# A change to a kernel

A Trainium2 kernel in raw Bass. Each change is traced through the code before it is run; then its result is given, and at the end why.

## The inputs

From the reference program:

~~~python
kernel_name = 'mk_lm_tower_d1_tok_ids768_r4_3e7bb3'
~~~

The reference program's inputs, by name, type and shape:

~~~text
x: int32 [64, 128]
fside_BSS_adj_cooc: float32 [64, 128, 128]
itok_BS_1_30519: int32 [64, 128]
fside_BSS_adj_het: float32 [64, 128, 128]
itok_BS_0_30521: int32 [64, 128]
fside_BSS_adj_isg: float32 [64, 128, 128]
itok_BS_1_30520: int32 [64, 128]
L0_tok_word_emb: float32 [30522, 192]
L0_tok_pos_emb: float32 [128, 192]
L0_tok_W_cooc: float32 [16, 192]
L0_tok_b_cooc: float32 [16]
L0_tok_W_het: float32 [16, 192]
L0_tok_b_het: float32 [16]
L0_tok_W_isg: float32 [16, 192]
L0_tok_b_isg: float32 [16]
L0_tok_W_proj: float32 [192, 240]
L0_tok_b_proj: float32 [192]
L0_tok_ln_gamma: float32 [192]
L0_tok_ln_beta: float32 [192]
L0_attn_w1: float32 [16, 3]
L0_attn_b1: float32 [16]
L0_attn_w2: float32 [16, 16]
L0_attn_b2: float32 [16]
L0_attn_w3: float32 [192, 16]
L0_attn_b3: float32 [192]
L0_attn_freq: float32 [16]
L0_attn_deltas_abs: float32 [192]
L0_attn_bias: float32 [192]
L0_ffn_Wr: float32 [8, 192]
L0_ffn_Wi: float32 [8, 768, 192]
L0_ffn_bi: float32 [8, 768]
L0_ffn_Wo: float32 [8, 192, 768]
L0_ffn_bo: float32 [8, 192]
~~~

## The kernel

This version passes the check below. Parts that the changes do not touch are left out, as marked.

~~~python
from contextlib import ExitStack
import concourse.bass as bass
from concourse import mybir
B, S, D = 64, 128, 192
V = 30522
GRAPHS, GD = 3, 16
E, F = 8, 768
D0 = 128
D1 = D - D0
PG = D1 + GRAPHS * GD
Q = 4
NQ = B // Q
FC = F // 128
WI, WO = 2 * F, FC * D
WE = WI + WO
UP, DOWN = WI + FC, WO + D
BLOB = UP + DOWN
XROW = 2 * D + 4
TS = 256
NT = (2 * B * S + E * (TS - 1)) // TS
NC = NT * TS // 128
CC = 8
NCH = D // CC
RING = 4
KG = GRAPHS * Q
QG = 4
GRP = QG * Q
NG = NQ // QG
XR = D // D1
HC = D // 2
PIECES = ((0, 8), (8, 24), (32, 32))
GROUPS = ((0, 32), (32, 32))
HALF = B // 2
W3 = 3
WB = 2
ROUNDS = -(-NT // WB)
FIRST = 3
AHEAD = 5
RX = 6
RY = 4
TG = 16
TB = B // TG
PICKS = 2 * TB
ID_0 = float((127 + 7 - B) * S)
NFFT = 2 * S
EPS_TOK, EPS_LN = 1e-12, 1e-5
TWO_PI = 6.283185307179586
# ... lines 48 to 50 left out
MAGIC = 12582912.0
SPARE = 2 * TS
LATE = 8
def tower(nc, t, out):
    fp32, bf16, i32, u32 = mybir.dt.float32, mybir.dt.bfloat16, mybir.dt.int32, mybir.dt.uint32
    ALU, ACT, AX = mybir.AluOpType, mybir.ActivationFunctionType, mybir.AxisListType
    ctx = ExitStack()
    with ctx:
        def sb(name, shape, dt=fp32):
            return ctx.enter_context(nc.sbuf_tensor(name, shape, dt))
        def sem(name):
            return ctx.enter_context(nc.semaphore(name))
        def repeat(ap, at, n):
            dims = [list(d) for d in ap.ap]
            dims.insert(at, [0, n])
            return bass.AP(tensor=ap.tensor, offset=ap.offset, ap=dims)
        def reverse(ap):
            dims = [list(d) for d in ap.ap]
            step, n = dims[-1]
            dims[-1] = [-step, n]
            return bass.AP(tensor=ap.tensor, offset=ap.offset + step * (n - 1), ap=dims)
        def after(eng, semaphore, value):
            if not isinstance(value, int) or value > 0:
                eng.wait_ge(semaphore, value)
        def steps(eng, n, body, first=1, last=0):
            for it in range(first):
                body(it)
            with eng.Fori(first, n - last) as it:
                body(it)
            for it in range(n - last, n):
                body(it)
        out_rows = out[0:B * S, :].rearrange("(b s) d -> b s d", s=S)
        kpad_d = nc.dram_tensor("kpad_d", (D, NFFT), fp32).ap()
        xtab_d = nc.dram_tensor("xtab_d", (B * S, XROW // 2), fp32).ap()
        blob_d = nc.dram_tensor("blob_d", (E, 128, BLOB), fp32).ap()
        def parts(room):
            up_w, down_w = room[:, 0:UP], room[:, UP:BLOB]
            return (up_w[:, 0:WI // 2].bitcast(bf16), up_w[:, WI // 2:WI].bitcast(bf16), up_w[:, WI:UP],
                    down_w[:, 0:WO // 2].bitcast(bf16), down_w[:, WO // 2:WO].bitcast(bf16), down_w[:, WO:DOWN])
# ... lines 90 to 137 left out
        U = U_room[:, 0:D * B]
# ... lines 139 to 155 left out
        def carve(n):
            at[0] += n
            assert at[0] <= 2 * GRAPHS * Q * D
            return rt[:, at[0] - n:at[0]]
# ... lines 160 to 163 left out
        def of_group(room, g):
            first, n = GROUPS[g]
            return room[:, E * first:E * (first + n)].rearrange("p (e b) -> p e b", e=E)
# ... lines 167 to 186 left out
        def sums(i):
            return bank[5 + i // 2][:, (i % 2) * NC:(i % 2 + 1) * NC]
# ... lines 189 to 191 left out
        def carve_h(n):
            at_h[0] += n
            assert at_h[0] <= D * B
            return flat[:, at_h[0] - n:at_h[0]]
# ... lines 196 to 203 left out
        bank = [ctx.enter_context(nc.psum_tensor(f"bank{i}", [128, 512], fp32)) for i in range(8)]
# ... lines 205 to 219 left out
        pool_turn = sem("pool_turn")
        sp_turn = sem("sp_turn")
        summed = sem("summed")
        colsum = sem("colsum")
        cs_ready = sem("cs_ready")
        emb_t = sem("emb_t")
# ... lines 226 to 237 left out
        w_lo = sem("w_lo")
        w_out = sem("w_out")
        toep_in = [sem(f"toep_in{s}") for s in range(RING)]
        turned = sem("turned")
# ... lines 242 to 256 left out
        router_mean = sem("router_mean")
        router_ready = sem("router_ready")
        exp_done = sem("exp_done")
        wts_done = sem("wts_done")
        hot_ready = sem("hot_ready")
        ranks = sem("ranks")
        eid_done = sem("eid_done")
        hot_q_ready = sem("hot_q_ready")
        hot_s_ready = sem("hot_s_ready")
        hot_p_ready = sem("hot_p_ready")
        pick_used = sem("pick_used")
        table = sem("table")
        ids_done = sem("ids_done")
        wi_in = [sem(f"wi_in{w}") for w in range(WB)]
        wo_in = [sem(f"wo_in{w}") for w in range(WB)]
        xg_in = [sem(f"xg_in{x}") for x in range(RX)]
        x_hi = sem("x_hi")
        x_lo = sem("x_lo")
        xg_t = sem("xg_t")
        xgT_ready = sem("xgT_ready")
        up = sem("up")
        gelu = sem("gelu")
        hid = sem("hid")
        down = sem("down")
        biased = sem("biased")
        yo_ready = sem("yo_ready")
        scat = [[sem(f"scat{h}{a}") for a in range(2)] for h in range(2)]
        block = ctx.enter_context(nc.Block())
        N_LOADS = 17
        def landed_by(q):
            return 16 * (q // 2 + 1)
        def store_expert(eng, e):
            eng.wait_ge(w_lo, e + 1)
            eng.dma_start(blob_d[bass.ds(e, 1), :, :].rearrange("e p x -> p (e x)"), blob[:, :]).then_inc(w_out, 16)
        @block.sync
        def _(sp):
            n = [0]
            def load(dst, src):
                n[0] += 1
                sp.dma_start(dst, src).then_inc(loaded, 16)
            sp.dma_start(ids_i[:, :, :], t["ids"].rearrange("p (j b) -> p j b", j=1 + GRAPHS)).then_inc(ids_in, 16)
            load(cst[:, :], t["cst"])
            load(wp0[:, :], t["WpT"][0:D0, :])
            load(wp1[:, :], t["WpT"][D0:D0 + PG, :])
            load(pos[:, :], t["pos"])
            load(bproj[:, :], t["b_proj"].partition_broadcast(128))
            load(scale_shift[:, :], t["gamma_beta"].partition_broadcast(128))
            pitch = 2 * GRAPHS * 128
            for c, first, rows in ((0, 0, D0), (1, 128 - D1, D1)):
                own = bass.AP(tensor=wg, offset=first * pitch + c * GRAPHS * 128 + D1,
                              ap=[[pitch, rows], [128 + GD, GRAPHS], [1, GD]])
                load(own, t["WgT"][c * D0:c * D0 + rows, :].rearrange("d (j g) -> d j g", j=GRAPHS))
            load(gbias[D1:PG, :], t["gbias"])
            for h in range(2):
                e = slice(h * E, (h + 1) * E)
                load(wr[:, h, e], t["WrT"][0:D0, :])
                load(wr[h * D1:(h + 1) * D1, 2, e], t["WrT"][D0:D, :])
            load(filt[:, 0, 0:3], t["filt"][0:D0, :])
            load(filt[0:D1, 1, 0:3], t["filt"][D0:D, :])
            load(net[:, 0:19 + D], t["net"])
            load(net[0:3, 19 + D:35 + D + S], t["net_in"])
            assert n[0] == N_LOADS, n[0]
            def load_adj(i, p):
                for j in range(GRAPHS):
                    sp.dma_start(adj_s[:, p, j, :, :].rearrange("p r h -> p (r h)"),
                                 t["adj"][j][bass.ds(i * Q, Q), :, :].rearrange("b (c r) h -> (b c) (r h)", r=Q)).then_inc(adj_in[p], 16)
            def load_expert(e):
                sp.dma_start(wst[:, :], t["wsrc"][bass.ds(e, 1), :, :].rearrange("e p x -> p (e x)")).then_inc(w_in, 16)
                bi, bo = parts(blob)[2], parts(blob)[5]
                sp.dma_start(bi, t["bi"][bass.ds(e, 1), :, :].rearrange("e p x -> p (e x)")).then_inc(w_in, 16)
                sp.dma_start(bo,
                              t["bo"][bass.ds(e, 1), :, :].rearrange("e o x -> o (e x)").to_broadcast([128, D])).then_inc(w_in, 16)
            load_adj(0, 0)
            load_adj(1, 1)
            load_expert(0)
            with sp.Fori(0, NQ // 2 - 1) as it:
                for p in range(2):
                    sp.wait_ge(colsum, 2 * it + p + 1)
                    load_adj(2 * it + p + 2, p)
                sp.wait_ge(w_out, 16 * (it + 1))
                sp.sem_inc(sp_turn, 1)
                load_expert(it + 1)
            sp.wait_ge(kready, 2)
            sp.dma_start(kpad_d[0:D0, :], kT[:, 0, :]).then_inc(kpad_stored, 16)
            sp.dma_start(kpad_d[D0:D, :], kT[0:D1, 1, :]).then_inc(kpad_stored, 16)
            sp.wait_ge(kpad_stored, 32)
            def load_toep(c, s):
                src = bass.AP(tensor=kpad_d.tensor, offset=c * (CC * NFFT), ap=[[1, 128], [NFFT, CC], [1, 128]])
                sp.dma_start(toep[:, s, :, :], src).then_inc(toep_in[s], 16)
            sp.wait_ge(gvec, NQ)
            for s in range(RING):
                load_toep(s, s)
            store_expert(sp, E - 1)
            with sp.Fori(1, NCH // RING) as it:
                for s in range(RING):
                    sp.wait_ge(turned, it * RING + s + 1 - RING)
                    load_toep(it * RING + s, s)
            def store_rows(g):
                sp.dma_start(out_rows[bass.ds(g * GRP, GRP), :, :].rearrange("b s d -> s b d"),
                             Hs[:, bass.ds(g * GRP, GRP), :]).then_inc(h_out, 16)
            def store_inputs(g):
                sp.wait_ge(wts_done, g // 2 + 1)
                sp.sem_inc(sp_turn, 1)
                sp.wait_ge(ln_done, QG * (g + 1))
                sp.sem_inc(sp_turn, 1)
                sp.dma_start(xtab_d[bass.ds(g * (GRP * S), GRP * S), :].rearrange("(b s) x -> s b x", s=S),
                             xrow_f[:, bass.ds(g * GRP, GRP), :]).then_inc(xrow_out, 16)
            sp.wait_ge(cast_done, 1)
            sp.dma_start(out[B * S:B * S + SPARE, :].rearrange("(a p) d -> p a d", p=128),
                         repeat(zero_f[:, 0, :], 1, SPARE // 128)).then_inc(h_out, 16)
            sp.wait_ge(conv_read, NCH)
            for g in range(NG):
                store_rows(g)
            for g in range(NG):
                store_inputs(g)
            sp.wait_ge(w_out, 16 * E)
            sp.wait_ge(xrow_out, 16 * NG)
            sp.wait_ge(eid_done, 1)
            def expert(q):
                return sp.value_load(eid[0:1, bass.ds(q, 1)], min_val=0, max_val=E - 1)
            def load_up(e, w):
                sp.dma_start(wbuf[w][:, 0:UP], blob_d[bass.ds(e, 1), :, 0:UP].rearrange("e p x -> p (e x)")).then_inc(wi_in[w], 16)
            def load_down(e, w):
                sp.dma_start(wbuf[w][:, UP:BLOB], blob_d[bass.ds(e, 1), :, UP:BLOB].rearrange("e p x -> p (e x)")).then_inc(wo_in[w], 16)
            for w in range(WB):
                load_up(expert(w), w)
                load_down(expert(w), w)
            def reload_up(q, w):
                e, held = expert(q), expert(q - WB)
                sp.wait_ge(gelu, FC // 2 * (q - WB + 1))
                sp.sem_inc(sp_turn, 1)
                with sp.If(e != held):
                    load_up(e, w)
                with sp.Else():
                    sp.sem_inc(wi_in[w], 16)
            def reload_down(q, w):
                e, held = expert(q), expert(q - WB)
                sp.wait_ge(biased, q - WB + 1)
                sp.sem_inc(sp_turn, 1)
                with sp.If(e != held):
                    load_down(e, w)
                with sp.Else():
                    sp.sem_inc(wo_in[w], 16)
            def reload(it):
                for w in range(WB):
                    q = WB * it + w
                    if isinstance(q, int) and q >= NT:
                        break
                    reload_up(q, w)
                    if not (isinstance(q, int) and q == WB):
                        reload_down(q - 1, 1 - w)
            reload(1)
            with sp.Fori(2, ROUNDS - 1) as it:
                reload(it)
            reload(ROUNDS - 1)
            reload_down(NT - 1, (NT - 1) % WB)
            sp.wait_ge(h_out, 16 * (NG + 1))
            for h in range(2):
                for a in range(2):
                    sp.wait_ge(scat[h][a], landed_by(NT - 1 - (NT - 1 - a) % 2))
        @block.gpsimd
        def _(pool):
            def gathers(i):
                p = i % 2
                if i > 0:
                    pool.wait_ge(ev_in[1 - p][0], 16 * Q * ((i - 1) // 2 + 1))
                after(pool, emb_t, i - 1)
                for b in range(Q):
# ... lines 425 to 435 left out
            pool.wait_ge(ids_in, 16)
            for i in range(NQ):
                gathers(i)
            for c in range(D0 // CC, NCH):
# ... lines 440 to 442 left out
            def fetch(q):
                after(pool, hid, q - RX + 1)
                for h in range(2):
                    pool.indirect_dma_start(xg_f[:, q % RX, h, :], None, xtab_d,
                                            bass.IndirectOffsetOnAxis(ap=id_g[:, 2 * q + h:2 * q + h + 1], axis=0)).then_inc(xg_in[q % RX], 16)
            def add_rows(q):
                before = held[q] if q in held else landed_by(q - 1)
                for h in range(2):
                    if q > 1:
                        pool.wait_ge(scat[h][q % 2], landed_by(q - 2))
                    if q > 0:
                        pool.wait_ge(scat[h][(q - 1) % 2], before)
                        pool.sem_inc(pool_turn, 1)
                pool.wait_ge(yo_ready, q + 1)
                for h in range(2):
                    pool.indirect_dma_start(out, bass.IndirectOffsetOnAxis(ap=id_s[:, 2 * q + h:2 * q + h + 1], axis=0), yo[:, q % RY, h, :], None,
                                            compute_op=ALU.add).then_inc(scat[h][q % 2], 16)
            pool.wait_ge(xrow_out, 16 * NG)
            pool.wait_ge(w_out, 16 * E)
            pool.wait_ge(ids_done, 1)
            for q in range(FIRST):
# ... lines 464 to 476 left out
        def _(pe):
            mm = nc.tensor.matmul
            pe.wait_ge(loaded, 16 * N_LOADS)
            mm(bank[7][0:16, 0:128], w1T, net_z, start=True, stop=True).then_inc(filt_step, 1)
            nc.tensor.transpose(bank[1][:, 0:128], pos[:, 0:D0], cst[:, 0:128])
            nc.tensor.transpose(bank[1][0:D1, 128:256], pos[:, D0:D], cst[:, 0:128]).then_inc(pos_t, 1)
            pe.wait_ge(pos_ts, 1)
            mm(bank[2][:, 0:D], posT0[:, :], wp0[:, :], start=True, stop=False)
            mm(bank[2][:, 0:D], posT1[:, :], wp1[0:D1, :], start=False, stop=True).then_inc(pos_t, 1)
            pe.wait_ge(cast_done, 1)
            for r in range(XR):
# ... lines 488 to 490 left out
            def filter_layer(n):
                pe.wait_ge(filt_in, n)
                if n == 1:
                    mm(bank[7][0:16, 128:256], w2T, sinb[:, 3, :], start=True, stop=True).then_inc(filt_step, 1)
                else:
                    mm(bank[7][:, 256:384], w3T[:, 0:D0], sinb[:, 4, :], start=True, stop=True)
                    mm(bank[7][0:D1, 384:512], w3T[:, D0:D], sinb[:, 4, :], start=True, stop=True).then_inc(filt_step, 1)
                    pe.wait_ge(kready, 2)
            def column_means(i, p):
                pe.wait_ge(summed, i + 1)
                after(pe, cs_ready, i)
                for j in range(GRAPHS):
                    k = p * KG + j * Q
                    last = mm(bank[0][:, k:k + Q], adj_s[:, p, j, 0, :], mean_w[:, :], start=True, stop=True)
                last.then_inc(colsum, 1)
            def turn_embeddings(it, i, p):
                after(pe, xt_ready, i)
                pe.wait_ge(emb_in[p], 16 * Q * (it + 1))
                for b in range(Q):
                    nc.tensor.transpose(bank[1][:, b * 128:(b + 1) * 128], emb_g[:, p, b, 0:D0], ident[:, :])
                    last = nc.tensor.transpose(bank[2][0:D1, b * 128:(b + 1) * 128], emb_g[:, p, b, D0:D], ident[:, :])
                last.then_inc(emb_t, 1)
            def graph_vectors(it, i, p):
                pe.wait_ge(cs_ready, i + 1)
                after(pe, gfeat_ready, i)
                for j in range(GRAPHS):
                    pe.wait_ge(ev_in[p][j], 16 * Q * (it + 1))
                    for b in range(Q):
                        k = j * Q + b
                        mm(bank[3][:, k:k + 1], ev_g[:, p, j, b, 0:D0], cs[:, p, k:k + 1], start=True, stop=True)
                        last = mm(bank[3][:, 16 + k:17 + k], ev_g[:, p, j, b, D - 128:D], cs[:, p, k:k + 1], start=True, stop=True)
                last.then_inc(gvec, 1)
            def graph_features(i):
                pe.wait_ge(gt_ready, i + 1)
                for j in range(GRAPHS):
                    for c in range(2):
                        last = mm(bank[3][:, 256:256 + Q], wg[:, c, j, :], gt_s[:, c, j * Q:(j + 1) * Q],
                                  start=j == 0 and c == 0, stop=j == GRAPHS - 1 and c == 1)
                last.then_inc(gfeat, 1)
            def project(i, p):
                after(pe, proj_read, i - 1)
                pe.wait_ge(gfeat_ready, i + 1)
                for b in range(Q):
                    ps = bank[4 + 2 * p + b // 2][:, (b % 2) * D:(b % 2 + 1) * D]
                    mm(ps, xt0[:, p, b * 128:(b + 1) * 128], wp0[:, :], start=True, stop=False)
                    last = mm(ps, xt1[0:PG, p, b * 128:(b + 1) * 128], wp1[:, :], start=False, stop=True)
                last.then_inc(proj, 1)
            def pair(it):
                for p in range(2):
                    i = 2 * it + p
                    opening = isinstance(it, int) and it == 0
                    turn_embeddings(it, i, p)
                    if not (isinstance(i, int) and i == NQ - 1):
                        column_means(i + 1, 1 - p)
                    graph_vectors(it, i, p)
                    graph_features(i)
                    if opening and p == 1:
                        filter_layer(2)
                    project(i, p)
                    if opening and p == 0:
                        filter_layer(1)
            column_means(0, 0)
            steps(pe, NQ // 2, pair, last=1)
            pe.wait_ge(rows_done, NQ)
            def chunk(it, s):
                c = it * RING + s
                pe.wait_ge(turned, c + 1)
                for k in range(CC):
                    n = 2 if k < CC - 1 else 1
                    last = mm(bank[6 + s % 2][:, k * B:(k + n) * B], tp[:, s % 2, k, :],
                              Ut[:, bass.ds(c * CC + k, n), :].rearrange("p c b -> p (c b)"), start=True, stop=True)
                last.then_inc(conv, 1)
            for s in range(RING):
                if s >= 2:
                    pe.wait_ge(conv_read, s - 1)
                chunk(0, s)
            with pe.Fori(1, NCH // RING) as it:
                for s in range(RING):
                    pe.wait_ge(conv_read, it * RING + s - 1)
                    chunk(it, s)
            def turn_quad(i):
# ... lines 572 to 575 left out
                for h in range(Q // 2):
                    b = i * Q + 2 * h
                    if i == 0 and h == 0:
                        pe.wait_ge(rest_done, NCH - D0 // CC)
                    for c, part in enumerate((Hs[:, b, 0:D0], Hs[:, b + 1, 0:D0], rest_h[:, b:b + 2, :].rearrange("p b d -> p (b d)"))):
# ... lines 581 to 583 left out
            def score(i):
                p = i % 2
                g = next(k for k, (first, n) in enumerate(GROUPS) if i * Q < first + n)
                pe.wait_ge(xnT_ready, i + 1)
                after(pe, chosen, g - 1)
                for h in range(Q // 2):
                    at_h = (i * Q - GROUPS[g][0] + 2 * h) * E
                    for r in range(XR):
                        last = mm(bank[3 + g % 2][:, at_h:at_h + 128], xnT[:, p, XR * h + r, :], wr[:, r, :], start=r == 0, stop=r == XR - 1)
                last.then_inc(logits, 1)
            def rank(g):
                pe.wait_ge(hot_ready, g + 1)
                first, n = GROUPS[g]
                place = bank[7][:, E * first:E * (first + n)]
                by_row = lambda ap: ap.rearrange("p e b -> p b e")
                mm(place, tri[:, :], by_row(of_group(ohb, g)), start=True, stop=False)
                last = mm(place, ones_b[:, :], by_row(of_group(cum, g)), start=False, stop=g == 0)
                for k in range(g):
                    ends = of_group(cum, k)[:, :, GROUPS[k][1] - 1]
                    last = mm(place, ones_b[:, :], repeat(ends, 1, n), start=False, stop=k == g - 1)
                last = mm(bank[0][:, 0:E], ones_b[:, :], of_group(cum, g)[:, :, n - 1], start=g == 0, stop=g == len(GROUPS) - 1)
                last.then_inc(ranks, 1)
            pe.wait_ge(router_ready, 1)
            turn_quad(0)
            for i in range(NQ):
                if i + 1 < NQ:
                    turn_quad(i + 1)
                score(i)
# ... lines 612 to 617 left out
            for x in (5, 6):
                mm(bank[x][:, 0:2 * NC], zero_b, ramp, start=True, stop=False)
            for g in range(TG):
                pe.wait_ge(hot_p_ready, g + 1)
                pe.wait_ge(hot_s_ready, g + 1)
                for i in range(PICKS):
                    last = mm(sums(i % TB), hot_p[:, g % 2, i // 2, :, i % 2], hot_s[:, g % 2, i // 2, :, i % 2], start=False, stop=False)
                last.then_inc(pick_used, 1)
            for x in (5, 6):
                last = mm(bank[x][:, 0:2 * NC], zero_b, ramp, start=False, stop=True)
            last.then_inc(table, 1)
            def idle_passes(n):
                for _ in range(n):
                    mm(bank[2][:, 0:128], zero_b, identb[:, :], start=True, stop=True)
            idle_passes(45)
            pe.wait_ge(ids_done, 1)
            idle_passes(40)
            xT_ps = bank[0][:, :].bitcast(bf16)
            def turn_rows(q):
                pe.wait_ge(x_lo, q + 1)
                for h in range(2):
                    for c in range(3):
                        last = nc.tensor.transpose(xT_ps[:, c * TS + h * 128:c * TS + h * 128 + 128],
                                                   xs[:, q % 2, h, c * 128:(c + 1) * 128], identb[:, :])
                last.then_inc(xg_t, 1)
            def up_tile(q):
# ... lines 644 to 648 left out
                for f in range(FC):
# ... lines 650 to 652 left out
                    a = slice(f * 128, (f + 1) * 128)
                    r = slice(F + f * 128, F + (f + 1) * 128)
                    mm(ps, hi[:, a], x0, start=True, stop=False)
                    mm(ps, hi[:, a], x2, start=False, stop=False)
                    mm(ps, lo[:, a], x0, start=False, stop=False)
                    mm(ps, hi[:, r], x1, start=False, stop=False)
                    last = mm(ps, lo[:, r], x1, start=False, stop=True)
                    if f % 2:
                        last.then_inc(up, 1)
            def down_tile(q):
                it, w = q // WB, q % W3
                hi, lo = parts(wbuf[q % WB])[3:5]
                pe.wait_ge(wo_in[q % WB], 16 * (it + 1))
                pe.wait_ge(hid, q + 1)
                after(pe, biased, q - W3 + 1)
                for h in range(2):
                    ps = bank[5 + w][:, h * D:(h + 1) * D]
                    for f in range(FC):
                        c = slice(f * D, (f + 1) * D)
                        n = slice(h * 128, (h + 1) * 128)
                        mm(ps, hh[w][:, f, n], hi[:, c], start=f == 0, stop=False)
                        mm(ps, hh[w][:, f, n], lo[:, c], start=False, stop=False)
                        last = mm(ps, hl[w][:, f, n], hi[:, c], start=False, stop=f == FC - 1)
                last.then_inc(down, 1)
            turn_rows(0)
            for q in range(NT):
                up_tile(q)
                if q + 1 < NT:
                    turn_rows(q + 1)
                if q > 0:
                    down_tile(q - 1)
            down_tile(NT - 1)
        @block.scalar
        def _(act):
            f = nc.scalar.activation
            act.wait_ge(pos_t, 1)
            f(posT0[:, :], bank[1][:, 0:128], ACT.Copy)
            f(posT1[:, :], bank[1][0:D1, 128:256], ACT.Copy).then_inc(pos_ts, 1)
            def filter_sine(n):
                act.wait_ge(filt_arg, n + 1)
                f(sinb[:, 3 + n, :], sinb[:, 2, :], ACT.Sin).then_inc(filt_in, 1)
            def filter_decay():
                trow = cst[:, 512:640]
                f(dec[:, 0, :], trow, ACT.Exp, scale=filt[:, 0, 3:4])
                f(dec[0:D1, 1, :], trow[0:D1, :], ACT.Exp, scale=filt[0:D1, 1, 3:4]).then_inc(dec_done, 1)
            filter_sine(0)
            act.wait_ge(cast_done, 1)
            act.wait_ge(loaded, 16 * N_LOADS)
            def column_copy(i, p):
                act.wait_ge(colsum, i + 1)
                after(act, gvec, i - 1)
                f(cs[:, p, :], bank[0][:, p * KG:(p + 1) * KG], ACT.Copy).then_inc(cs_ready, 1)
            def embedding_copy(i, p):
                act.wait_ge(emb_t, i + 1)
                after(act, proj, i - 1)
                f(xt0[:, p, :], bank[1][:, :], ACT.Copy)
                f(xt1[0:D1, p, :], bank[2][0:D1, :], ACT.Copy).then_inc(xt_ready, 1)
            def graphs(i, p):
                act.wait_ge(gvec, i + 1)
                f(gt_s[:, 0, :], bank[3][:, 0:KG], ACT.Copy)
                f(gt_s[:, 1, :], bank[3][:, 16:16 + KG], ACT.Copy).then_inc(gt_ready, 1)
                act.wait_ge(gfeat, i + 1)
                f(xt1[D1:PG, p, :].rearrange("p (b s) -> p b s", b=Q), repeat(bank[3][D1:PG, 256:256 + Q], 2, 128), ACT.Relu,
                  bias=gbias[D1:PG, :]).then_inc(gfeat_ready, 1)
            def normal(i, p):
                act.wait_ge(ln_ready, i + 1)
                for b in range(Q):
                    last = f(Ut[:, :, bass.ds(i * Q + b, 1)].rearrange("p c b -> p (c b)"),
                             Hs[:, bass.ds(i * Q + b, 1), :].rearrange("p b d -> p (b d)"), ACT.Identity,
                             scale=ln2[:, p, 0, b:b + 1], bias=ln2[:, p, 1, b:b + 1])
                last.then_inc(rows_done, 1)
            def split_hi(e):
                act.wait_ge(w_in, 48 * (e + 1))
                f(parts(blob)[0], wst[:, 0:WI], ACT.Copy)
                f(parts(blob)[3], wst[:, WI:WE], ACT.Copy).then_inc(w_hi, 1)
            def pairs(it):
                for p in range(2):
                    i = 2 * it + p
                    embedding_copy(i, p)
                    if not (isinstance(i, int) and i == NQ - 1):
                        column_copy(i + 1, 1 - p)
                    graphs(i, p)
                    if isinstance(i, int) and i == 0:
                        filter_decay()
                        filter_sine(1)
                    if p:
                        split_hi(it)
                    if not (isinstance(i, int) and i == 0):
                        normal(i - 1, 1 - p)
                if not (isinstance(it, int) and it > 0):
                    store_expert(act, it)
            column_copy(0, 0)
            steps(act, NQ // 2, pairs, last=1)
            def turn(it, s):
                act.wait_ge(toep_in[s], 16 * (it + 1))
                after(act, conv, it * RING + s - 1)
                f(tp[:, s % 2, :, :], reverse(toep[:, s, :, :]), ACT.Copy).then_inc(turned, 1)
            turn(0, 0)
            turn(0, 1)
            normal(NQ - 1, 1)
            for s in range(2, RING):
                turn(0, s)
            with act.Fori(1, NCH // RING) as it:
                for s in range(RING):
                    turn(it, s)
            def seeds(k):
                first, n = PIECES[k]
                b = slice(first, first + n)
                act.wait_ge(var_ready, k + 1)
                f(seed[:, 1, b], seed[:, 0, b], ACT.Sqrt, scale=-2.0).then_inc(seed_ready, 1)
            def turned_for(b):
                return max(0, min(NQ, -(-((b + 1) * XROW // 2 - 72 * B) // (Q * D1))))
            def row_part(b):
                if b % Q == 0:
                    act.wait_ge(moments_done, next(k for k, (first, n) in enumerate(PIECES) if b < first + n) + 1)
                last = f(xrow_f[:, b, 0:D], Hs[:, b, :], ACT.Identity, scale=ln3[:, 0, b:b + 1], bias=ln3[:, 1, b:b + 1])
                if b % Q == Q - 1:
                    last.then_inc(ln_done, 1)
            def turned_parts(i):
                p = i % 2
                src = (bank[1], bank[2]) if p == 0 else (bank[5], bank[6])
                act.wait_ge(xn_t, i + 1)
                after(act, logits, i - 1)
                f(xnT[:, p, 0:4, :], src[0][:, :].rearrange("p (c n) -> p c n", c=4), ACT.Copy)
                f(xnT[:, p, 4:6, :], src[1][:, 0:256].rearrange("p (c n) -> p c n", c=2), ACT.Copy).then_inc(xnT_ready, 1)
            def gap_exp(h):
                act.wait_ge(gap_ready, h + 1)
                b = slice(h * HALF, (h + 1) * HALF)
                f(wsm[:, 1, b], wsm[:, 0, b], ACT.Exp).then_inc(exp_done, 1)
            f(junk[:, :], mean_w[:, 0:1], ACT.Sqrt)
            done = 0
            for i in range(NQ):
                turned_parts(i)
                if i in (0, 5, 12):
                    seeds((0, 5, 12).index(i))
                if i == NQ - 1:
                    gap_exp(0)
                while done < min(3 * (i - 1), 8 + 3 * max(0, i - 6)):
                    assert turned_for(done) <= i + 1
                    row_part(done)
                    done += 1
            for b in range(done, B):
                if b == done + 14:
                    gap_exp(1)
                row_part(b)
            f(junk[:, :], mean_w[:, 0:1], ACT.Gelu)
            for g in range(TG):
                act.wait_ge(hot_q_ready, g + 1)
                after(act, pick_used, g - 1)
                for k in range(2):
                    m = slice(k * TB // 2, (k + 1) * TB // 2)
                    last = f(hot_s[:, g % 2, m, :, :], hot_q[:, g % 2, m, :, :], ACT.Copy, scale=powers[:, k, g:g + 1])
                last.then_inc(hot_s_ready, 1)
            def row_hi(q):
                act.wait_ge(xg_in[q % RX], 32 * (q // RX + 1))
                after(act, xg_t, q - 1)
                f(xs[:, q % 2, :, 0:D], xg_f[:, q % RX, :, 0:D], ACT.Copy).then_inc(x_hi, 1)
            row_hi(0)
            act.wait_ge(h_out, 16 * (NG + 1))
            def hidden(q, w):
                bi = parts(wbuf[q % WB])[2]
                for c in range(0, FC, 2):
                    act.wait_ge(up, FC // 2 * q + c // 2 + 1)
                    for d in (c, c + 1):
                        ps = bank[2 + c // 2][:, (d % 2) * TS:(d % 2 + 1) * TS]
                        f(hh[w][:, d, :], ps, ACT.Gelu, bias=bi[:, d:d + 1])
                        last = f(hf[w][:, d, :], ps, ACT.Gelu, bias=bi[:, d:d + 1])
                    last.then_inc(gelu, 1)
            for q in range(NT):
                if q + 1 < NT:
                    row_hi(q + 1)
                after(act, down, q - W3 + 1)
                hidden(q, q % W3)
        @block.vector
        def _(dve):
# ... lines 828 to 856 left out
            def filter_argument(n):
                dve.wait_ge(filt_step, n + 1)
                fence()
                v.tensor_scalar(sinb[:, 0, :], bank[7][0:16, n * 128:(n + 1) * 128], net_cols[:, n:n + 1], net_cols[:, 2:3], ALU.add, ALU.mult)
                fence()
                v.tensor_scalar(sinb[:, 1, :], sinb[:, 0, :], 1.0 / TWO_PI, MAGIC, ALU.mult, ALU.add)
                fence()
                v.tensor_scalar(sinb[:, 1, :], sinb[:, 1, :], MAGIC, None, ALU.subtract)
                src = sinb[:, 0, :]
                if n:
                    dve.wait_ge(filt_in, n)
                for c in (C1, C2, C3):
                    fence()
                    v.scalar_tensor_tensor(sinb[:, 2, :], sinb[:, 1, :], -c, src, ALU.mult, ALU.add)
                    src = sinb[:, 2, :]
                fence()
                v.tensor_scalar(sinb[:, 2, :], sinb[:, 2, :], 3.1415925, -3.1415925, ALU.min, ALU.max).then_inc(filt_arg, 1)
            def filter_taps():
                dve.wait_ge(filt_step, 3)
                dve.wait_ge(dec_done, 1)
                for c, n in ((0, D0), (1, D1)):
                    kk = kT[0:n, c, 0:S]
                    v.tensor_scalar(kk, bank[7][0:n, 256 + 128 * c:384 + 128 * c], filt[0:n, c, 1:2], 1.0 / NFFT, ALU.add, ALU.mult)
                    fence()
                    v.tensor_tensor(kk, kk, dec[0:n, c, :], ALU.mult)
                    fence()
                    v.tensor_tensor(kT[0:n, c, S - 1:S], kT[0:n, c, S - 1:S], filt[0:n, c, 2:3], ALU.add).then_inc(kready, 1)
            dve.wait_ge(pos_t, 2)
            v.tensor_tensor(posb[:, :], bank[2][:, 0:D], bproj[:, :], ALU.add).then_inc(pos_done, 1)
            dve.wait_ge(router_mean, 1)
            for h in range(2):
                e = slice(h * E, (h + 1) * E)
                half = slice(h * D1, (h + 1) * D1)
                v.tensor_tensor(wr[:, h, e], wr[:, h, e], bank[5][:, e], ALU.subtract)
                last = v.tensor_tensor(wr[half, 2, e], wr[half, 2, e], bank[5][half, e], ALU.subtract)
            last.then_inc(router_ready, 1)
            def rsqrt(n, out_ap, eps):
                y, t, x = rs[:, 0, 0:n], rs[:, 1, 0:n], rs[:, 2, 0:n]
                v.tensor_scalar(x, mv[:, 0:n, 1], eps, None, ALU.add)
                fence()
                v.tensor_scalar(y.bitcast(i32), x.bitcast(i32), 1, None, ALU.logical_shift_right)
                v.tensor_scalar(x, x, -0.5, None, ALU.mult)
                fence()
                v.tensor_scalar(y.bitcast(i32), y.bitcast(i32), -1.0, float(0x5F3759DF), ALU.mult, ALU.add)
                for step in range(3):
                    fence()
                    v.tensor_tensor(t, y, y, ALU.mult)
                    fence()
                    v.tensor_tensor(t, t, x, ALU.mult)
                    fence()
                    v.scalar_tensor_tensor(out_ap if step == 2 else y, t, 1.5, y, ALU.add, ALU.mult)
                fence()
            def aggregate(n):
                fence()
                for b in range(n):
                    v.bn_aggr(mv[:, b, :], stats[:, b, :])
                fence()
            def moments(n, src):
                for b in range(n):
                    v.bn_stats(stats[:, b, :], src(b))
                aggregate(n)
            def rows(i, p):
                dve.wait_ge(proj, i + 1)
                for h in range(Q // 2):
                    last = v.tensor_tensor(ys[:, p, 2 * h:2 * h + 2, :], bank[4 + 2 * p + h][:, 0:2 * D].rearrange("p (b d) -> p b d", b=2),
                                           repeat(posb[:, :], 1, 2), ALU.add)
                last.then_inc(proj_read, 1)
                fence()
                moments(Q, lambda b: ys[:, p, b, :])
                rsqrt(Q, ln1[:, :], EPS_TOK)
                h = lambda b: Hs[:, bass.ds(i * Q + b, 1), :].rearrange("p b d -> p (b d)")
                for b in range(Q):
                    v.scalar_tensor_tensor(ys[:, p, b, :], ys[:, p, b, :], mv[:, b, 0:1], gamma[:, :], ALU.subtract, ALU.mult)
                fence()
                for b in range(Q):
                    v.scalar_tensor_tensor(h(b), ys[:, p, b, :], ln1[:, b:b + 1], beta[:, :], ALU.mult, ALU.add)
                fence()
                moments(Q, h)
                after(dve, rows_done, i - 1)
                rsqrt(Q, ln2[:, p, 0, :], EPS_LN)
                v.scalar_tensor_tensor(ln2[:, p, 1, :], mv[:, 0:Q, 0], -1.0, ln2[:, p, 0, :], ALU.mult, ALU.mult).then_inc(ln_ready, 1)
                fence()
            def split_lo(e):
                dve.wait_ge(w_hi, e + 1)
                hi_up, lo_up, _, hi_down, lo_down, _ = parts(blob)
                v.tensor_tensor(lo_up, wst[:, 0:WI], hi_up, ALU.subtract)
                v.tensor_tensor(lo_down, wst[:, WI:WE], hi_down, ALU.subtract).then_inc(w_lo, 1)
            def row_sums(i, p, turn):
                dve.wait_ge(adj_in[p], 16 * GRAPHS * turn)
                a = adj_s[:, p, :, :, :]
                v.tensor_tensor(a[:, :, 0:2, :], a[:, :, 0:2, :], a[:, :, 2:4, :], ALU.add)
                fence()
                v.tensor_tensor(a[:, :, 0, :], a[:, :, 0, :], a[:, :, 1, :], ALU.add).then_inc(summed, 1)
            row_sums(0, 0, 1)
            row_sums(1, 1, 1)
            filter_argument(0)
            def pairs(it):
                if not (isinstance(it, int) and it == NQ // 2 - 1):
                    row_sums(2 * it + 2, 0, it + 2)
                rows(2 * it, 0)
                if isinstance(it, int) and it == 0:
                    filter_argument(1)
                    filter_taps()
                if not (isinstance(it, int) and it > 0):
                    split_lo(it)
                if not (isinstance(it, int) and it == NQ // 2 - 1):
                    row_sums(2 * it + 3, 1, it + 2)
                rows(2 * it + 1, 1)
            steps(dve, NQ // 2, pairs, last=1)
            split_lo(E - 1)
            fence()
            v.memset(seg[:, :, :], 1.0)
            fence()
            v.memset(seg[:, :, 0:1], 0.0)
            def add_conv(it, s):
                c = it * RING + s
                dve.wait_ge(conv, c + 1)
                h = Hs[:, :, bass.ds(c * CC, CC)]
                v.tensor_tensor(h, h, bank[6 + s % 2][:, :].rearrange("p (c b) -> p b c", b=B), ALU.add).then_inc(conv_read, 1)
            fence()
            def block_stats(r, places):
                for b in places:
                    v.bn_stats(hstats[:, b, r, :], Hs[:, b:b + 1, r * D1:(r + 1) * D1].rearrange("p b d -> p (b d)"))
            per = D1 // CC
            with dve.Fori(0, per // RING) as it:
                for s in range(RING):
                    add_conv(it, s)
            for c in range(per, NCH):
                add_conv(c // RING, c % RING)
                fence()
                r, k = c // per - 1, c % per
                if r == 0:
                    block_stats(0, range(B * k // per, B * (k + 1) // per))
                elif k < per - 1:
                    block_stats(1, range(B * k // (per - 1), B * (k + 1) // (per - 1)))
            fence()
            def variances(k):
                first, n = PIECES[k]
                block_stats(2, range(first, first + n))
                fence()
                for b in range(first, first + n):
                    v.bn_aggr(hmv[:, b, :], hstats[:, b, :, :])
                fence()
                b = slice(first, first + n)
                v.tensor_scalar(seed[:, 0, b], hmv[:, b, 1], EPS_LN, -0.5, ALU.add, ALU.mult).then_inc(var_ready, 1)
            def scales(k):
                first, n = PIECES[k]
                b = slice(first, first + n)
                dve.wait_ge(seed_ready, k + 1)
                t = rs[:, 0, 0:n]
                v.reciprocal(seed[:, 2, b], seed[:, 1, b])
                fence()
                v.tensor_tensor(t, seed[:, 2, b], seed[:, 2, b], ALU.mult)
                fence()
                v.tensor_tensor(t, t, seed[:, 0, b], ALU.mult)
                fence()
                v.scalar_tensor_tensor(ln3[:, 0, b], t, 1.5, seed[:, 2, b], ALU.add, ALU.mult)
                fence()
                v.scalar_tensor_tensor(ln3[:, 1, b], hmv[:, b, 0], -1.0, ln3[:, 0, b], ALU.mult, ALU.mult).then_inc(moments_done, 1)
            def choices(g):
                first, n = GROUPS[g]
                b = slice(first, first + n)
                dve.wait_ge(logits, (first + n) // Q)
                lg = bank[3 + g % 2][:, 0:n * E].rearrange("p (b e) -> p b e", b=n)
                rev = repeat(rev_e[:, :], 1, n)
                src = lg
                for k in range(2):
                    v.tensor_reduce(best[:, k, 0:n], src, AX.X, ALU.max)
                    fence()
                    v.tensor_tensor(pick[:, 0, 0:n, :], src, repeat(best[:, k, 0:n], 2, E), ALU.is_equal)
                    fence()
                    v.tensor_tensor(pick[:, 0, 0:n, :], pick[:, 0, 0:n, :], rev, ALU.mult)
                    fence()
                    v.tensor_reduce(best[:, 2 + k, 0:n], pick[:, 0, 0:n, :], AX.X, ALU.max)
                    fence()
                    v.tensor_tensor(oh[:, k, b, :], rev, repeat(best[:, 2 + k, 0:n], 2, E), ALU.is_equal)
                    fence()
                    if k == 0:
                        v.scalar_tensor_tensor(pick[:, 1, 0:n, :], oh[:, 0, b, :], -3.0e38, lg, ALU.mult, ALU.add).then_inc(chosen, 1)
                        fence()
                        src = pick[:, 1, 0:n, :]
                v.tensor_tensor(wsm[:, 0, b], best[:, 1, 0:n], best[:, 0, 0:n], ALU.subtract)
            def hot_sum(g):
                first, n = GROUPS[g]
                b = slice(first, first + n)
                flat_e = lambda ap: ap.rearrange("p e b -> p (e b)")
                v.tensor_tensor(of_group(ohb, g).rearrange("p e b -> p b e"), oh[:, 0, b, :], oh[:, 1, b, :], ALU.add)
                fence()
                v.tensor_tensor_scan(flat_e(of_group(cum, g)), flat_e(seg), flat_e(of_group(ohb, g)), 0.0,
                                     ALU.mult, ALU.add).then_inc(hot_ready, 1)
            def gaps(h):
                b = slice(h * HALF, (h + 1) * HALF)
                v.tensor_tensor(wsm[:, 0, b], wsm[:, 0, b], ln3[:, 0, b], ALU.mult).then_inc(gap_ready, 1)
            def shares(h):
                b = slice(h * HALF, (h + 1) * HALF)
                dve.wait_ge(exp_done, h + 1)
                v.tensor_scalar(wsm[:, 2, b], wsm[:, 1, b], 1.0, None, ALU.add)
                fence()
                v.reciprocal(wsm[:, 3, b], wsm[:, 2, b])
                fence()
                v.tensor_copy(xrow_f[:, b, D], wsm[:, 3, b])
                v.scalar_tensor_tensor(xrow_f[:, b, D + 1], wsm[:, 1, b], 1.0, wsm[:, 3, b], ALU.subtract, ALU.mult).then_inc(wts_done, 1)
# ... lines 1059 to 1099 left out
            def one_hot(out, places, g, width):
                here = places[:, g, :, :].rearrange("p k (m i) -> p (k m) i", i=2)
                return v.tensor_tensor(out, repeat(iota_r[:, 0:width, :], 1, PICKS // 2), repeat(here, 2, width), ALU.is_equal)
# ... lines 1103 to 1142 left out
            fence()
            dve.sem_inc(ids_done, 1)
            def row_lo(q):
                dve.wait_ge(x_hi, q + 1)
                rows, split = xg_f[:, q % RX, :, :], xs[:, q % 2, :, :]
                v.tensor_tensor(split[:, :, D:D + D1], rows[:, :, D0:D], split[:, :, D0:D], ALU.subtract)
                v.tensor_tensor(split[:, :, D + D1:2 * D], rows[:, :, 0:D0], split[:, :, 0:D0], ALU.subtract).then_inc(x_lo, 1)
            def transposed(q, w):
                dve.wait_ge(xg_t, q + 1)
                v.tensor_copy(xgT[:, w, :, :], bank[0][:, :].bitcast(bf16)[:, 0:3 * TS].rearrange("p (c n) -> p c n", c=3)).then_inc(xgT_ready, 1)
            def weights(q, w):
                for h in range(2):
                    v.scalar_tensor_tensor(wk[:, w, h:h + 1], xg_f[:, q % RX, h, D + 1:D + 2], row_k[:, 2 * q + h:2 * q + h + 1],
                                           xg_f[:, q % RX, h, D:D + 1], ALU.mult, ALU.add)
            def split_hidden(q, w, blocks):
                for c in blocks:
                    dve.wait_ge(gelu, FC // 2 * q + c // 2 + 1)
                    last = v.tensor_tensor(hl[w][:, c:c + 2, :], hf[w][:, c:c + 2, :], hh[w][:, c:c + 2, :], ALU.subtract)
                return last
            def bias_out(q):
                w, x = q % W3, q % RY
                for h in range(2):
                    if q >= RY:
                        dve.wait_ge(scat[h][q % 2], landed_by(q - RY))
                dve.wait_ge(down, q + 1)
                v.tensor_tensor(yo[:, x, :, :], bank[5 + w][:, 0:2 * D].rearrange("p (h d) -> p h d", h=2),
                                repeat(parts(wbuf[q % WB])[5], 1, 2), ALU.add).then_inc(biased, 1)
                fence()
                for h in range(2):
                    last = v.tensor_scalar(yo[:, x, h, :], yo[:, x, h, :], wk[:, w, h:h + 1], None, ALU.mult)
                last.then_inc(yo_ready, 1)
# ... lines 1174 to 1190 left out
def kernel(**inputs):
    import numpy as np
    import concourse.bacc as bacc
    from concourse.bass_utils import run_bass_kernel_spmd
    a = {k: np.asarray(x) for k, x in inputs.items()}
    L = "L0_tok_"
# ... lines 1197 to 1200 left out
    cst = np.concatenate([np.eye(128, dtype=np.float32), (r[:, None] < r[None, :]).astype(np.float32),
                          np.tile(np.arange(256, dtype=np.float32), (128, 1)), np.tile(t[::-1], (128, 1)), r[:, None],
# ... lines 1203 to 1226 left out
    }
    nc = bacc.Bacc("TRN2", target_bir_lowering=False, num_devices=1)
    feeds, handles = {}, {}
    for name, x in arrays.items():
        feeds[f"in_{name}"] = np.ascontiguousarray(x)
        handles[name] = nc.dram_tensor(f"in_{name}", x.shape, mybir.dt.from_np(x.dtype), kind="ExternalInput").ap()
    handles["adj"] = [handles[f"adj{j}"] for j in range(GRAPHS)]
    out = nc.dram_tensor("out_0", (B * S + SPARE, D), mybir.dt.float32, kind="ExternalOutput").ap()
# ... lines 1235 to 1238 left out
~~~

## The check

Each version is built for the chip and then run in the instruction-level simulator with its race detector on. The run must end, and the outputs must be finite and agree with the reference within bounds. A version can fail by a data race, a semaphore race, a deadlock, NaN or inf, wrong values, a read of memory that it has not written, or a refusal by the build. The simulator fills memory that was never written with NaN and refuses most reads of bytes that still belong to an earlier tile.

## Change 1, to the kernel above

~~~diff
--- before.py
+++ after.py
@@ -329,13 +329,24 @@
             load_adj(0, 0)
             load_adj(1, 1)
             load_expert(0)
-            with sp.Fori(0, NQ // 2 - 1) as it:
+            with sp.Fori(0, E // 2 - 1) as it:
                 for p in range(2):
                     sp.wait_ge(colsum, 2 * it + p + 1)
                     load_adj(2 * it + p + 2, p)
-                sp.wait_ge(w_out, 16 * (it + 1))
-                sp.sem_inc(sp_turn, 1)
-                load_expert(it + 1)
+                    sp.wait_ge(w_out, 16 * (2 * it + p + 1))
+                    sp.sem_inc(sp_turn, 1)
+                    load_expert(2 * it + p + 1)
+            sp.wait_ge(colsum, E - 1)
+            load_adj(E, 0)
+            sp.wait_ge(w_out, 16 * (E - 1))
+            sp.sem_inc(sp_turn, 1)
+            load_expert(E - 1)
+            sp.wait_ge(colsum, E)
+            load_adj(E + 1, 1)
+            with sp.Fori(E // 2, NQ // 2 - 1) as it:
+                for p in range(2):
+                    sp.wait_ge(colsum, 2 * it + p + 1)
+                    load_adj(2 * it + p + 2, p)
             sp.wait_ge(kready, 2)
             sp.dma_start(kpad_d[0:D0, :], kT[:, 0, :]).then_inc(kpad_stored, 16)
             sp.dma_start(kpad_d[D0:D, :], kT[0:D1, 1, :]).then_inc(kpad_stored, 16)
@@ -346,7 +357,6 @@
             sp.wait_ge(gvec, NQ)
             for s in range(RING):
                 load_toep(s, s)
-            store_expert(sp, E - 1)
             with sp.Fori(1, NCH // RING) as it:
                 for s in range(RING):
                     sp.wait_ge(turned, it * RING + s + 1 - RING)
@@ -725,24 +735,31 @@
                 act.wait_ge(w_in, 48 * (e + 1))
                 f(parts(blob)[0], wst[:, 0:WI], ACT.Copy)
                 f(parts(blob)[3], wst[:, WI:WE], ACT.Copy).then_inc(w_hi, 1)
-            def pairs(it):
+            def pairs(it, prepared):
                 for p in range(2):
                     i = 2 * it + p
                     embedding_copy(i, p)
                     if not (isinstance(i, int) and i == NQ - 1):
                         column_copy(i + 1, 1 - p)
+                    if not (prepared or isinstance(i, int) and i == 0):
+                        store_expert(act, i - 1)
                     graphs(i, p)
                     if isinstance(i, int) and i == 0:
+                        split_hi(0)
                         filter_decay()
                         filter_sine(1)
-                    if p:
-                        split_hi(it)
                     if not (isinstance(i, int) and i == 0):
                         normal(i - 1, 1 - p)
-                if not (isinstance(it, int) and it > 0):
-                    store_expert(act, it)
+                    if not (prepared or isinstance(i, int) and i == 0):
+                        split_hi(i)
             column_copy(0, 0)
-            steps(act, NQ // 2, pairs, last=1)
+            pairs(0, False)
+            with act.Fori(1, E // 2) as it:
+                pairs(it, False)
+            store_expert(act, E - 1)
+            with act.Fori(E // 2, NQ // 2 - 1) as it:
+                pairs(it, True)
+            pairs(NQ // 2 - 1, True)
             def turn(it, s):
                 act.wait_ge(toep_in[s], 16 * (it + 1))
                 after(act, conv, it * RING + s - 1)
@@ -950,20 +967,28 @@
             row_sums(0, 0, 1)
             row_sums(1, 1, 1)
             filter_argument(0)
-            def pairs(it):
+            def pairs(it, prepared):
                 if not (isinstance(it, int) and it == NQ // 2 - 1):
                     row_sums(2 * it + 2, 0, it + 2)
+                if not (prepared or isinstance(it, int) and it == 0):
+                    split_lo(2 * it - 1)
                 rows(2 * it, 0)
                 if isinstance(it, int) and it == 0:
+                    split_lo(0)
                     filter_argument(1)
                     filter_taps()
-                if not (isinstance(it, int) and it > 0):
-                    split_lo(it)
                 if not (isinstance(it, int) and it == NQ // 2 - 1):
                     row_sums(2 * it + 3, 1, it + 2)
+                if not (prepared or isinstance(it, int) and it == 0):
+                    split_lo(2 * it)
                 rows(2 * it + 1, 1)
-            steps(dve, NQ // 2, pairs, last=1)
+            pairs(0, False)
+            with dve.Fori(1, E // 2) as it:
+                pairs(it, False)
             split_lo(E - 1)
+            with dve.Fori(E // 2, NQ // 2 - 1) as it:
+                pairs(it, True)
+            pairs(NQ // 2 - 1, True)
             fence()
             v.memset(seg[:, :, :], 1.0)
             fence()
~~~

### Trace

1. Hunks in order.
 - sp load loop: one expert per `i` instead of one per pair. `Fori(0, E // 2 - 1)` runs it = 0..2, then a peeled part follows, then `Fori(E // 2, NQ // 2 - 1)` with it = 4..6. It touches `adj_s`, `wst`, `blob`, `adj_in`, `w_in`, `w_out`, `sp_turn`.
 - sp: `store_expert(sp, E - 1)` goes away.
 - act: `pairs(it, prepared)` moves `split_hi` and `store_expert` to once per `i`. `store_expert(act, E - 1)` stands between the loops.
 - dve: `pairs(it, prepared)` places `split_lo(2 * it - 1)` after the even `row_sums` and `split_lo(2 * it)` after the odd one. `split_lo(0)` follows `rows(0, 0)`, and `split_lo(E - 1)` follows the first loop.

2. Which adjacency blocks and experts does sp load? First loop: `load_adj` 2..7 and experts 1..6. Peeled part: `load_adj(8, 0)`, `load_expert(7)`, `load_adj(9, 1)`. Second loop, it = 4..6: blocks 10..15. With 0, 1 and expert 0 loaded before, that is 16 blocks and 8 experts, each once. Coverage is complete.

3. Coverage on act and dve. On act, `split_hi(0)` is at i = 0, and at i = 1..7 there is `store_expert(act, i - 1)` followed by `split_hi(i)`, with `store_expert(act, 7)` after. On dve: `split_lo(0)`; it = 1 gives 1 and 2; it = 2 gives 3 and 4; it = 3 gives 5 and 6; then 7. Each expert is split and stored once, so the final waits for `16 * E` have enough increments. Whether the waits can be met in program order is a separate question.

4. Can `load_expert(e + 1)` overwrite `wst` or `blob` too early? It follows `sp.wait_ge(w_out, 16 * (2 * it + p + 1))`, the full count for store e. That store follows `eng.wait_ge(w_lo, e + 1)`, which `split_lo(e)` raises after reading `wst`, and it in turn waits on `w_hi`. The Trainium skill's DMA page says the full increment means that all data has landed. So the reuse of the two buffers is ordered, and `w_in` gains its next 48 only after the earlier expert is finished.

5. Opening trip, i = 0. On act: `embedding_copy(0)`, `column_copy(1)`, `graphs(0)`, then `split_hi(0)` with `w_in` >= 48 from the initial `load_expert(0)`. On dve: `row_sums(2, 0, 2)` waits for `adj_in[0]` >= 16 * 3 * 2 = 96. sp issues `load_adj(2, 0)` after `colsum` >= 1, before any `w_out` wait, so that is met. `rows(0, 0)` gets `proj` 1, and `split_lo(0)` gets `w_hi` 1.

6. Does the filter chain lock against the store at i = 1? act waits in `store_expert(act, 0)` for `w_lo` >= 1 before `graphs(1)`; PE needs `gt_ready` 2 from it before `filter_layer(2)`; dve's `filter_taps` needs `filt_step` 3. dve raised `w_lo` in `split_lo(0)`, which precedes `filter_argument(1)` and `filter_taps()`. act also reaches `filter_sine(1)` before the store, its `filt_arg` 2 coming from `filter_argument(1)`. `column_copy(2, 0)` ahead of the store needs `colsum` 3, hence `summed` 3, which `row_sums(2, 0, 2)` has raised. This chain moves.

7. sp after that. It = 0, p = 0: `w_out` >= 16 is met by store 0, and `load_expert(1)` is issued. p = 1: `colsum` >= 2 is met, `load_adj(3, 1)` is issued, then `sp.wait_ge(w_out, 32)`, then `load_expert(2)`. Only at it = 1, p = 0 does sp issue `load_adj(4, 0)`. So block 4 stands behind the completed store of expert 1.

8. What does the store of expert 1 need? On act, i = 1 ends with `normal(0, 0)` and `split_hi(1)`, which has `w_in` >= 96 from `load_expert(1)`. In the loop at it = 1, i = 2 reaches `store_expert(act, 1)` only after `embedding_copy` and `column_copy(3, 1)`, and it then needs `w_lo` >= 2. `w_lo` is raised only by `split_lo`, so the second increment must come from `split_lo(1)` on dve.

9. Where does dve run `split_lo(1)`? In `pairs(0, False)` the second half runs `row_sums(3, 1, 2)`, met by `load_adj(3, 1)`. The condition on `split_lo(2 * it)` is false for it = 0, and `rows(1, 1)` ends the trip. At it = 1 the first statement is `row_sums(2 * it + 2, 0, it + 2)`, that is `row_sums(4, 0, 3)`; `split_lo(2 * it - 1)` stands after it.

10. `row_sums(4, 0, 3)` runs `dve.wait_ge(adj_in[p], 16 * GRAPHS * turn)` with p = 0: 16 * 3 * 3 = 144. Each `load_adj` adds 3 * 16 = 48. Blocks 0 and 2 give 96; the remaining 48 come from block 4. Per step 7, block 4 is not issued until `w_out` reaches 32.

11. This closes a cycle: dve waits for `adj_in[0]` 144 in front of `split_lo(1)`; sp waits for `w_out` 32 in front of `load_adj(4, 0)`; act's store of expert 1 needs `w_lo` 2, which stands behind the dve wait. Could anything break it? `adj_in` is raised in `load_adj` only, on the sp queue. `w_out` is raised in `store_expert` only, now always from act. dve's waits run in its program order, so `split_lo(1)` cannot pass `row_sums(4, 0, 3)`. No printed line offers another source.

12. The old code for comparison of the waits: sp issued both `load_adj(2, 0)` and `load_adj(3, 1)` before `w_out` >= 16, and dve ran `split_lo(0)` in trip 0 before it needed block 4. So from block 4 on each block's load stood behind a store whose split came earlier on dve. The new per-`p` wait at it = 0, p = 1 asks for a store one expert ahead of dve.

13. Remaining places. Removing `store_expert(sp, E - 1)` takes its `w_lo` wait from sp; the act store now carries that wait, and sp later waits for `16 * E`. The loops with `prepared` True only omit the expert work. No new operand form or buffer appears. The body of `gathers` is partly left out, but its printed waits on `emb_t` and `ev_in` do not feed `adj_in`, `w_lo` or `w_out`.

14. Weighing. The buffer reuse is ordered by full-count waits and no earlier race was found in the changed lines. The cycle in steps 7 to 11 depends on no timing: sp at `w_out` 32, dve at `adj_in[0]` 144 and act at `w_lo` 2 (or at a wait before it) stop on every schedule. The forecast is a deadlock early in the second pair of quads.

Verdict before the run: it deadlocks (chance of passing: 3 in 100).

### Result

The version deadlocked.

~~~text
DeadlockException: Deadlock detected!
simulate(): machine quiescent with 30 timeline(s) still parked — deadlock:
  Core 0: SP waits for ACT, ACT waits for DVE, DVE waits for SP.
  The program has branches, so an instruction said to be still to come may never run.
  Core 0: SP is stuck at I-134 (EventSemaphore, just before kernel.py:324): w_out (Sem141) is 16 and must be >= 32. ACT I-10119 (DMACopy, kernel.py:290) would add 16, but comes 1 instruction after I-15237, where ACT is stuck; 2 more instructions would add to it.
  Core 0: ACT is stuck at I-15237 (FusedRegOps, just before kernel.py:290): w_lo (Sem140) is 1 and must be >= 2. DVE I-12348 (TensorTensor, kernel.py:960) would add 1, but com
~~~

## Trying a fix

Steps 7 to 11 found it: SP lacks `w_out` 32, ACT `w_lo` 2, and DVE waits for SP. The printed message is cut. DVE must run each split before the row sums whose load needs its store. `split_lo(2 * it)` behind `row_sums(2 * it + 3, ...)` repeats the slip.

~~~diff
--- before.py
+++ after.py
@@ -969,8 +969,8 @@
             filter_argument(0)
             def pairs(it, prepared):
+                if not (prepared or isinstance(it, int) and it == 0):
+                    split_lo(2 * it - 1)
                 if not (isinstance(it, int) and it == NQ // 2 - 1):
                     row_sums(2 * it + 2, 0, it + 2)
-                if not (prepared or isinstance(it, int) and it == 0):
-                    split_lo(2 * it - 1)
                 rows(2 * it, 0)
                 if isinstance(it, int) and it == 0:
@@ -978,8 +978,8 @@
                     filter_argument(1)
                     filter_taps()
+                if not (prepared or isinstance(it, int) and it == 0):
+                    split_lo(2 * it)
                 if not (isinstance(it, int) and it == NQ // 2 - 1):
                     row_sums(2 * it + 3, 1, it + 2)
-                if not (prepared or isinstance(it, int) and it == 0):
-                    split_lo(2 * it)
                 rows(2 * it + 1, 1)
             pairs(0, False)
~~~

Block k waits for the store of expert k - 3, and its split now precedes `row_sums` of block k. That split needs only `split_hi(k - 3)`, behind `normal(k - 4)`, whose rows DVE has finished. The store needs `colsum` k, raised from `row_sums(k - 1)`, also finished. Counts and buffers stay unchanged. The remaining risk is a race that the deadlock hid, or an overlap in left-out lines, and it looks small. Chance of passing: 88 in 100.

The patched version passed the check.

The pass confirms that the swapped order clears the deadlock; no race showed, and the patched version was not run on a chip. Neither hunk was tested alone. The patch cures the fault and keeps one expert per quad. The order it replaces could never have run: the row sums of blocks 4 to 9 need the very splits that stood behind them. The forecast's "Block k waits for the store of expert k - 3" is true of blocks 3 to 9; `load_adj` of 10 to 15 follows no new `w_out` wait.

## Why change 1 failed

The rule, from the code and message: on each engine, work that another engine's wait needs must stand before this engine's own wait for what follows that wait. Before the change, `split_lo(it)` stood in the trip ahead of the first row sums whose loads followed its store. On a chip the same waits would hang (not run); the Trainium skill's hang page lists unsatisfiable semaphore waits as a cause.

The trace in hindsight. Steps 7 to 11 decided it, and their counts hold when recounted. The trace did not name the second cycle, `row_sums(5, 1, 3)` ahead of `split_lo(2)`; the patched version moves that split too, but no run shows that cycle by itself. Step 13 touched the left-out body of `gathers`, relying only on its printed waits, and the verdict did not rest on it.

To carry over. When a producer's loop gains a wait between loads, check in each consumer's program order that the work which satisfies it stands before the consumer's own wait for the next load, at both halves of the unrolled trip.
